# A change to a kernel

A Trainium2 kernel in raw Bass. Each change is traced through the code before it is run; then its result is given, and at the end why.

## The inputs

From the reference program:

~~~python
kernel_name = 'mk_hybrid_d1_jaxref_r8_7be352'
~~~

The reference program's inputs, by name, type and shape:

~~~text
L0_attn_a_x: float32 [2, 512, 256]
L0_attn_a_qkv: float32 [256, 768]
L0_attn_a_o_proj: float32 [256, 256]
L0_attn_a_gamma: float32 [256]
L0_attn_a_beta: float32 [256]
L0_attn_b_D_param: float32 [256]
L0_attn_b_log_dt: float32 [256]
L0_attn_b_A_real_log: float32 [256, 8]
L0_attn_b_A_imag: float32 [256, 8]
L0_attn_b_C_re: float32 [256, 8]
L0_attn_b_C_im: float32 [256, 8]
L0_ffn_gate_w: float32 [256, 768]
L0_ffn_up_w: float32 [256, 768]
L0_ffn_down_w: float32 [768, 256]
L0_ffn_gate_scale: float32 [768]
L0_ffn_up_scale: float32 [768]
L0_ffn_down_scale: float32 [256]
~~~

## The kernel

This version passes the check below. Parts that the changes do not touch are left out, as marked.

~~~python
from contextlib import ExitStack
import numpy as np
import concourse.bass as bass
from concourse import mybir
F32 = mybir.dt.float32
F16 = mybir.dt.float16
BF16 = mybir.dt.bfloat16
U32 = mybir.dt.uint32
I32 = mybir.dt.int32
ALU = mybir.AluOpType
ACT = mybir.ActivationFunctionType
AX_X = mybir.AxisListType.X
P = 128
# ... lines 14 to 24 left out
def hybrid_layer(nc, x, qkv, o_proj, gamma, beta, d_param, log_dt, a_real_log, a_imag, c_re, c_im,
                 gate_w, up_w, down_w, gate_scale, up_scale, down_scale, out):
    B, S, H = x.shape
    KEY = qkv.shape[1] // 3
    I = gate_w.shape[1]
    N = a_imag.shape[1]
    T = S // P
    C = H // P
    M = I // P
    K = B * T
    HN = C * N
    assert KEY == H and C == 2 and T == 4 and B == 2 and H * 2 == 512
    ctx = ExitStack()
    with ctx:
        def sb(name, shape, dt=F32):
            return ctx.enter_context(nc.sbuf_tensor(name, shape, dt))
        def sem(name):
            return ctx.enter_context(nc.semaphore(name))
        x_in = sb("x_in", [P, K, H])
        x_plus = sb("x_plus", [P, K, H])
        x1 = sb("x1", [P, K, H])
        x2 = sb("x2", [P, K, H])
        x3 = x_plus
        x4 = x_in
        normed = sb("normed", [P, K, H])
        h_rows = sb("h_rows", [P, T, H])
        scaled_down = sb("scaled_down", [P, K, H])
        qkv_sb = sb("qkv_sb", [P, C, 3 * KEY])
        wo_sb = sb("wo_sb", [P, C, H])
        w_turned = sb("w_turned", [P, 3, C, H])
        wqk = sb("wqk", [P, C, H])
        wvo = sb("wvo", [P, C, H])
        xn_cols = sb("xn_cols", [P, B, C, S])
        g_cols = sb("g_cols", [P, B, C, S])
        v_rows = sb("v_rows", [P, B, T, H])
        probs = sb("probs", [P, 2, S])
        probs_cols = sb("probs_cols", [P, 2, S])
        neg_max = sb("neg_max", [P, K])
        row_sum = sb("row_sum", [P, K])
        inv_sum = sb("inv_sum", [P, K])
        gate_raw = sb("gate_raw", [P, C, I])
        up_raw = sb("up_raw", [P, C, I])
        down_raw = sb("down_raw", [P, M, H])
# ... lines 68 to 72 left out
        down16 = sb("down16", [P, M, H], BF16)
        largest = sb("largest", [P, 4])
        beyond = sb("beyond", [P, 4])
        down_scale_all = sb("down_scale_all", [P, H])
        ident = sb("ident", [P, P])
# ... lines 78 to 81 left out
        neg_half = sb("neg_half", [P, K])
# ... lines 83 to 89 left out
        stats = sb("stats", [P, 4, K, 6])
        mean_var = sb("mean_var", [P, 4, K, 2])
        var_eps = sb("var_eps", [P, 5, K])
        rstd = sb("rstd", [P, 5, K])
        one_rstd = sb("one_rstd", [P, K])
        std = sb("std", [P, K])
        mean_rstd = sb("mean_rstd", [P, 4, K])
        neg_mean_rstd = sb("neg_mean_rstd", [P, 4, K])
        neg_x_plus = sb("neg_x_plus", [P, K])
# ... lines 99 to 104 left out
        FUSED = 4
        fused = sb("fused", [P, FUSED, S])
        f_head = sb("f_head", [P, M, S], F16)
        f_tail = sb("f_tail", [P, M, S], F16)
        s4d_in = sb("s4d_in", [P, 4, HN])
        e_in = sb("e_in", [P, HN + C])
        s4d = sb("s4d", [P, 40, HN + C])
        two_k = sb("two_k", [P, HN + C], I32)
        taps = sb("taps", [P, 2, C])
        taps_all = sb("taps_all", [P, 2, H])
# ... lines 115 to 121 stand in the diff
        a_loaded, c_loaded = sem("a_loaded"), sem("c_loaded")
# ... lines 123 to 129 stand in the diff
        scales_turned, scales_ready = sem("scales_turned"), sem("scales_ready")
        dve_step = sem("dve_step")
        stats_ready = [sem(f"stats_ready{n}") for n in range(4)]
        rstd_ready = [sem(f"rstd_ready{n}") for n in range(4)]
        shift_ready = [sem(f"shift_ready{n}") for n in range(4)]
        std_ready, z2_ready, conv_ready = sem("std_ready"), sem("z2_ready"), sem("conv_ready")
        z_ready, z_by_act, z_turned = sem("z_ready"), sem("z_by_act"), sem("z_turned")
        xn_by_act, xn_by_dve = sem("xn_by_act"), sem("xn_by_dve")
        w_turned_pe, w_turned_ready = sem("w_turned_pe"), sem("w_turned_ready")
        wqk_made, wvo_made, wqk_ready, wvo_ready = sem("wqk_made"), sem("wvo_made"), sem("wqk_ready"), sem("wvo_ready")
# ... lines 140 to 144 left out
        attn_made, x1_ready = sem("attn_made"), sem("x1_ready")
# ... lines 146 to 149 left out
        grid_ready, gate_up_ready, down_ready = sem("grid_ready"), sem("gate_up_ready"), sem("down_ready")
        down_rounded = sem("down_rounded")
# ... lines 152 to 158 left out
        tanh_in, tanh_out, trig_in, trig_out, magnitude_ready, taps_ready = sem("tanh_in"), sem("tanh_out"), sem("trig_in"), sem("trig_out"), sem("magnitude_ready"), sem("taps_ready")
# ... lines 160 to 187 left out
        BANK_WT, BANK_WQK, BANK_WVO, BANK_PARAMS, BANK_SCALES, BANK_NORMS = [4, 5, 3], 2, 3, 7, 4, 5
        BANK_Z = [[0, 1], [4, 5]]
        BANK_G = [[6, 7], [0, 1]]
        BANK_V = [[2, 3], [4, 5]]
        BANK_S, BANK_PT, BANK_O = [6, 7], [2, 3], [0, 1]
# ... lines 193 to 197 left out
        BANK_H, BANK_GATE, BANK_UP, BANK_DOWN = [4, 5], [6, 2], [7, 3], [0, 1]
# ... lines 199 to 203 left out
        def _(sp):
            def load_x(n):
                sp.dma_start(x_in[:, 2 * n:2 * n + 2, :], x_tiles[:, 2 * n:2 * n + 2, :]).then_inc(x_loaded[n], 16)
            def load_chunks(to, array, loaded):
                sp.dma_start(to, array.rearrange("(c p) n -> p c n", p=P)).then_inc(loaded, 16)
            def load_rows(to, vectors, loaded):
                at = 0
                for vector in vectors:
                    n = vector.shape[0] // P
                    sp.dma_start(to[at:at + n, :], vector.rearrange("(m p) -> m p", p=P)).then_inc(loaded, 16)
# ... lines 214 to 216 left out
            load_x(1)
            load_chunks(qkv_sb[:, :, KEY:2 * KEY], qkv[:, KEY:2 * KEY], k_loaded)
            load_rows(param_rows, (gamma, beta, log_dt, d_param), params_loaded)
            load_chunks(qkv_sb[:, :, 2 * KEY:], qkv[:, 2 * KEY:], v_loaded)
            load_x(2)
            load_x(3)
            load_chunks(wo_sb[:], o_proj, wo_loaded)
            load_rows(scale_rows, (gate_scale, up_scale), scales_loaded)
            load_chunks(gate_raw[:], gate_w, w_loaded[0])
# ... lines 226 to 237 stand in the diff
                sp.wait_ge(x4_by_pool, k + 2)
                store(slice(k, k + 2))
            sp.wait_ge(x4_by_dve, 2)
            store(slice(T, T + 2))
            for t in (2, 3):
                sp.wait_ge(x4_by_dve, t + 1)
                store(slice(T + t, T + t + 1))
            sp.wait_ge(out_stored, 16 * 5)
        @block.gpsimd
        def _(pool):
# ... lines 248 to 252 left out
            step(pool.memset(ident[:], 0.0))
            pool.affine_select(out=ident[:], in_=ident[:], compare_op=ALU.not_equal, fill=1.0, base=0,
# ... lines 255 to 259 left out
            def inverse_std(n, k, count=1, twice=False, negative_mean=False, with_std=False):
                pool.wait_ge(stats_ready[n], k + count)
                factor, eps = (1.0 + EPS, EPS * EPS) if twice else (1.0, EPS)
                mark(pool.tensor_scalar(var_eps[:, n, k:k + count], mean_var[:, n, k:k + count, 1], factor, eps, ALU.mult, ALU.add))
                if negative_mean:
                    mark(pool.tensor_scalar(mean_rstd[:, n, k:k + count], mean_var[:, n, k:k + count, 0], -1.0, 1.0,
                                            ALU.mult, ALU.mult))
                settle()
                power = pool.tensor_tensor(rstd[:, n, k:k + count], var_eps[:, n, k:k + count], neg_half[:, 0:count], ALU.pow)
                power.then_inc(rstd_ready[n], count)
                if not negative_mean:
                    return
                pool.wait_ge(rstd_ready[n], k + count)
                if with_std:
                    pool.tensor_tensor(std[:, k:k + count], var_eps[:, n, k:k + count], rstd[:, n, k:k + count],
                                       ALU.mult).then_inc(std_ready, count)
                pool.tensor_tensor(neg_mean_rstd[:, n, k:k + count], mean_rstd[:, n, k:k + count],
                                   rstd[:, n, k:k + count], ALU.mult).then_inc(shift_ready[n], count)
# ... lines 278 to 286 left out
            def taps_begin():
                pool.wait_ge(c_loaded, 32)
                pool.wait_ge(magnitude_ready, 1)
                pool.wait_ge(trig_out, 1)
                product(17, at(14), at(16))
                product(19, at(12), at(12))
                settle()
                mark(pool.tensor_scalar(at(18), at(17), 1.0, 1.0, ALU.add, ALU.mult))
                mark(pool.tensor_scalar(at(19), at(19), -2.0, 1.0, ALU.mult, ALU.mult))
                settle()
                product(22, at(18), at(11))
                settle()
                product(20, at(18), at(19))
                product(24, ci, at(22))
                settle()
                product(21, at(20), at(17), ALU.add)
                product(23, cr, at(22))
                settle()
                product(25, cr, at(21))
                product(26, ci, at(21))
                mark(pool.tensor_scalar(at(35), at(21), 1.0, 1.0, ALU.add, ALU.mult))
                settle()
            def taps_middle():
                product(25, at(25), at(24), ALU.subtract)
                product(26, at(23), at(26), ALU.add)
                settle()
                product(30, at(25), decay)
                product(31, at(26), omega)
                product(33, at(25), omega)
                product(34, at(26), decay)
                settle()
                product(32, at(31), at(30), ALU.subtract)
                product(34, at(33), at(34), ALU.add)
                settle()
                product(33, at(32), at(29))
                product(34, at(34), at(29))
                settle()
                product(35, at(35), at(33))
                product(36, at(34), at(22))
                settle()
                product(37, at(35), at(36), ALU.add)
                settle()
            def taps_end():
                parts = [s4d[:, n, 0:HN].rearrange("p (c n) -> p c n", c=C) for n in (33, 37)]
                width = N
                while width > 1:
                    width //= 2
                    for part in parts:
                        mark(pool.tensor_tensor(part[:, :, 0:width], part[:, :, 0:width], part[:, :, width:2 * width], ALU.add))
                    settle()
                mark(pool.tensor_scalar(s4d[:, 38, 0:C], parts[0][:, :, 0], 2.0, 1.0, ALU.mult, ALU.mult))
                settle()
                pool.tensor_tensor(taps[:, 0, :], s4d[:, 38, 0:C], d_params, ALU.add)
                pool.tensor_scalar(taps[:, 1, :], parts[1][:, :, 0], 2.0, 1.0, ALU.mult, ALU.mult).then_inc(taps_ready, 1)
            def constants():
# ... lines 342 to 349 left out
                pool.tensor_copy(ident16[:], ident[:]).then_inc(consts_ready, 1)
# ... lines 351 to 358 left out
            def round_weight(w, rounded, ready):
# ... lines 360 to 363 left out
                for part in pieces:
                    last = pool.tensor_tensor(flat(rounded)[:, part], lifted[w][:, part], grid[w][:, part], ALU.subtract)
                last.then_inc(ready, 1)
# ... lines 367 to 375 left out
            for k in range(0, T, 2):
                inverse_std(0, k, 2, twice=True)
            constants()
            for k in range(T, K, 2):
                inverse_std(0, k, 2, twice=True, negative_mean=True)
            round_weight(0, gate16, gate_up_ready)
            x_plus_scales()
            angle_squares()
            round_weight(1, up16, gate_up_ready)
            def tail(s, m):
                j = part_of(s, m)
                pool.wait_ge(f_head_ready, j + 1)
                pool.tensor_tensor(f_of(f_tail, j), fused_of(j), f_of(f_head, j), ALU.subtract).then_inc(f_tail_by_pool, 1)
            def add_x1(k):
                pool.wait_ge(down_read, k + 1)
                pool.tensor_tensor(x2[:, k, :], scaled_down[:, k, :], x1[:, k, :], ALU.add).then_inc(x2_by_pool, 1)
            def add_x3(k):
                pool.wait_ge(down_read, K + k + 1)
# ... lines 394 to 411 stand in the diff
                pool.tensor_scalar(down16[:, m, :], down_q[:, m, :], bound[:, 6, m:m + 1], 1.0, ALU.mult,
                                   ALU.mult).then_inc(down_ready, 1)
# ... lines 414 to 426 stand in the diff
            tail(2, 4)
            for t in range(T):
                lag_tap(t)
# ... lines 430 to 442 stand in the diff
            inverse_std(3, 6, 2, negative_mean=True)
            tail(4, 2)
            for k in range(T):
                add_x3(k)
            tail(5, 2)
        @block.scalar
        def _(act):
            def turned(w):
                act.wait_ge(w_turned_pe, w + 1)
                act.activation(w_turned[:, w, :, :].rearrange("p c n -> p (c n)"), psum[:, BANK_WT[w], :],
                               ACT.Copy).then_inc(w_turned_ready, 1)
            def xn_chunk(b):
                act.wait_ge(params_ready, 1)
                act.wait_ge(z_turned, C * b + 1)
                act.activation(xn_cols[:, b, 0, :], psum[:, BANK_Z[b][0], :], ACT.Identity, scale=gammas[:, 0:1],
                               bias=betas[:, 0:1]).then_inc(xn_by_act, 1)
            def g_part(b):
                act.wait_ge(g_made, C * b + 1)
                act.activation(g_cols[:, b, 0, :], psum[:, BANK_G[b][0], :], ACT.Copy,
                               scale=float(KEY) ** -0.5).then_inc(g_by_act, 1)
            def v_part(b):
                act.wait_ge(v_made, 2 * b + 1)
                act.activation(v_rows[:, b, 0:2, :].rearrange("p t n -> p (t n)"), psum[:, BANK_V[b][0], :],
                               ACT.Copy).then_inc(v_by_act, 1)
            act.dma_start(e_in[:, 0:HN].rearrange("p (c n) -> p c n", c=C),
                          a_real_log.rearrange("(c p) n -> p c n", p=P)).then_inc(a_loaded, 16)
            with nc.allow_non_contiguous_dma(reason="256 time steps, one per partition"):
# ... lines 470 to 477 left out
            act.activation(wqk[:].rearrange("p c n -> p (c n)"), psum[:, BANK_WQK, :], ACT.Copy).then_inc(wqk_ready, 1)
            xn_chunk(0)
            turned(2)
            for k in range(T, K):
# ... lines 482 to 486 left out
            act.activation(wvo[:].rearrange("p c n -> p (c n)"), psum[:, BANK_WVO, :], ACT.Copy).then_inc(wvo_ready, 1)
# ... lines 488 to 494 left out
            act.activation(scales[:], psum[:, BANK_SCALES, 0:2 * M], ACT.Copy).then_inc(scales_ready, 1)
# ... lines 496 to 506 left out
            def exp_scores(k):
# ... lines 508 to 511 left out
                act.activation(probs[:, k % 2, 0:W], psum[:, BANK_S[k % 2], 0:W], ACT.Exp,
                               bias=neg_max[:, k:k + 1], accum_out=row_sum[:, k:k + 1]).then_inc(probs_ready, 1)
            def copy_probs(k):
                W = P * (k % T + 1)
                act.wait_ge(probs_turned, k + 1)
                if k >= 2:
                    act.wait_ge(attn_made, k - 1)
                act.activation(probs_cols[:, k % 2, 0:W], psum[:, BANK_PT[k % 2], 0:W],
                               ACT.Copy).then_inc(probs_cols_ready, 1)
            def copy_h(s):
                for c in range(C):
                    act.wait_ge(h_turned, C * s + c + 1)
                    act.activation(h_head[:, c, cols(s)], psum[:, BANK_H[c], cols(s)], ACT.Copy).then_inc(h_head_ready, 1)
# ... lines 525 to 529 left out
            copy_probs(0)
            v_part(1)
            for k in range(T):
                add_norm(k)
            for k in range(2, K):
                exp_scores(k)
                copy_probs(k - 1)
                if k < 2 + T:
                    add_norm(k + 2)
                if k == 6:
# ... lines 540 to 547 stand in the diff
                if u >= 2:
                    act.wait_ge(fused_ready, u - 1)
                act.activation(gated[:, u % 2, cols(s)], psum[:, BANK_GATE[m % 2], cols(s)], ACT.Silu,
                               scale=gate_scales[:, m:m + 1]).then_inc(gated_ready, 1)
            def head(s, m):
                j = part_of(s, m)
                act.wait_ge(fused_ready, unit(s, PARTS[j][1][-1]) + 1)
                act.activation(f_of(f_head, j), fused_of(j), ACT.Copy).then_inc(f_head_ready, 1)
            def z_rows(k):
                act.wait_ge(shift_ready[2], k + 1)
                act.activation(normed[:, k, :], x2[:, k, :], ACT.Identity, scale=rstd[:, 2, k:k + 1],
# ... lines 559 to 564 stand in the diff
            normalise(1, 3)
            gate(0, 2)
            head(0, 0)
            gate(0, 3)
            gate(0, 4)
            head(0, 2)
            copy_h(1)
            gate(0, 5)
# ... lines 573 to 578 stand in the diff
            head(1, 0)
            gate(1, 3)
            normalise(1, 6)
# ... lines 582 to 603 stand in the diff
            head(2, 4)
            normalise(3, 2)
            normalise(3, 3)
            head(2, 5)
            copy_h(3)
            gate(3, 0)
            gate(3, 1)
            head(3, 0)
            gate(3, 2)
            head(3, 1)
            z_rows(4)
            z_rows(5)
            gate(3, 3)
            head(3, 2)
            z_rows(6)
            z_rows(7)
            gate(3, 4)
            head(3, 3)
            put_mean_back(0)
            put_mean_back(1)
            gate(3, 5)
            head(3, 4)
            normalise(3, 4)
            normalise(3, 5)
            head(3, 5)
            copy_h(4)
            gate(4, 0)
            gate(4, 1)
            gate(4, 2)
            head(4, 0)
            gate(4, 3)
# ... lines 635 to 638 left out
            gate(4, 4)
            head(4, 2)
            gate(4, 5)
            copy_h(5)
            gate(5, 0)
            head(4, 4)
            for m in range(1, 4):
                gate(5, m)
                if m % 2 == 0:
                    head(5, m - 2)
            gate(5, 4)
            head(5, 2)
            head(5, 4)
            gate(5, 5)
            head(5, 5)
        @block.vector
        def _(dve):
# ... lines 656 to 679 left out
            def xn_chunk(b):
                dve.wait_ge(params_ready, 1)
                dve.wait_ge(z_turned, C * b + 2)
                dve.tensor_scalar(xn_cols[:, b, 1, :], psum[:, BANK_Z[b][1], :], gammas[:, 1:2], betas[:, 1:2],
                                  ALU.mult, ALU.add).then_inc(xn_by_dve, 1)
            def g_chunk(b):
                dve.wait_ge(g_made, C * b + 2)
                dve.tensor_scalar(g_cols[:, b, 1, :], psum[:, BANK_G[b][1], :], float(KEY) ** -0.5, None,
                                  ALU.mult).then_inc(g_by_dve, 1)
            def v_half(b):
                dve.wait_ge(v_made, 2 * b + 2)
                dve.tensor_copy(v_rows[:, b, 2:4, :].rearrange("p t n -> p (t n)"),
                                psum[:, BANK_V[b][1], :]).then_inc(v_by_dve, 1)
# ... lines 693 to 709 left out
            def exp_times_dt():
                dve.wait_ge(omega_loaded, 16)
                for c in range(C):
                    dt = s4d[:, 7, HN + c:HN + c + 1]
                    cs = slice(N * c, N * c + N)
                    dve.tensor_scalar(s4d[:, 8, cs], s4d[:, 7, cs], dt, -1.0, ALU.mult, ALU.mult)
                    mark(dve.tensor_scalar(s4d[:, 13, cs], s4d_in[:, 1, cs], dt, None, ALU.mult))
                settle()
# ... lines 718 to 731 left out
            halves = [slice(M * H // 2 * n, M * H // 2 * (n + 1)) for n in range(2)]
            def lift_down():
                dve.wait_ge(grid_ready, 3)
                for part in halves:
                    mark(dve.tensor_tensor(flat(down_raw)[:, part], flat(down_raw)[:, part], grid[2][:, part], ALU.add))
            def lower_down():
                settle()
                for part in halves:
                    last = dve.tensor_tensor(flat(down_q)[:, part], flat(down_raw)[:, part], grid[2][:, part], ALU.subtract)
                last.then_inc(down_rounded, 1)
            def largest_weight(w):
                rounded = (gate16, up16, down_q)[w]
                mark(dve.tensor_reduce(largest[:, w:w + 1], flat(rounded), AX_X, ALU.max, apply_absolute_value=True))
            def mark_beyond():
                settle()
                step(dve.tensor_reduce(largest[:, 3:4], largest[:, 0:3], AX_X, ALU.max))
                dve.tensor_scalar(beyond[:, 0:1], largest[:, 3:4], FP8_LARGEST, None, ALU.is_gt).then_inc(beyond_ready, 1)
            def void_beyond():
                dve.wait_ge(beyond_summed, 1)
                dve.tensor_scalar(beyond[:, 1:2], psum[:, BANK_H[0], 0:1], 0.0, 3e38, ALU.is_gt,
                                  ALU.mult).then_inc(beyond_read, 1)
                dve.wait_ge(beyond_read, 1)
                step(dve.tensor_scalar(beyond[:, 2:3], beyond[:, 1:2], 3e38, None, ALU.mult))
                step(dve.tensor_tensor(beyond[:, 3:4], beyond[:, 2:3], beyond[:, 2:3], ALU.subtract))
                step(dve.tensor_scalar(down_scale_all[:], down_scale_all[:], beyond[:, 3:4], None, ALU.add))
            def read_norms():
                dve.wait_ge(norms_made, 1)
                mark(dve.tensor_scalar(bound[:, 0, :], psum[:, BANK_NORMS, 0:M], 2.26, 5e-4, ALU.mult, ALU.add))
                dve.tensor_scalar(bound[:, 1, :], psum[:, BANK_NORMS, M:2 * M], 2.26, 5e-4, ALU.mult,
# ... lines 761 to 771 left out
            def fit_powers():
                dve.wait_ge(bound_ready, 1)
                step(dve.tensor_scalar(bound[:, 5, :].bitcast(U32), bound[:, 4, :].bitcast(U32), 0x7F800000, None, ALU.bitwise_and))
                step(dve.tensor_scalar(bound[:, 6, :], bound[:, 5, :], 2.0**-80, 2.0**-14, ALU.max, ALU.mult))
                step(dve.reciprocal(bound[:, 7, :], bound[:, 6, :]))
                dve.tensor_tensor(up_scales_fit[:], up_scales, bound[:, 7, :], ALU.mult).then_inc(fit_ready, 1)
            def h_tails(s):
                for c in range(C):
                    dve.wait_ge(h_head_ready, C * s + c + 1)
                    dve.tensor_tensor(h_tail[:, c, cols(s)], psum[:, BANK_H[c], cols(s)], h_head[:, c, cols(s)],
                                      ALU.subtract).then_inc(h_tail_ready, 1)
            def row_max(k):
                dve.wait_ge(scores_made, k + 1)
                dve.tensor_reduce(neg_max[:, k:k + 1], psum[:, BANK_S[k % 2], 0:P * (k % T + 1)], AX_X, ALU.max,
                                  negate=True).then_inc(max_ready, 1)
            def attention_out(k):
# ... lines 788 to 791 left out
                dve.scalar_tensor_tensor(out=x1[:, k, :], in0=psum[:, BANK_O[k % 2], 0:H], scalar=inv_sum[:, k:k + 1],
                                         in1=x_plus[:, k, :], op0=ALU.mult, op1=ALU.add).then_inc(x1_ready, 1)
                dve.wait_ge(x1_ready, k + 1)
                tile_stats(1, [k], x1)
            first_stats(0)
            normalise((0, 1))
            first_stats(2)
            exp_reduce()
            normalise((2, 3))
# ... lines 801 to 840 stand in the diff
                k, t = j % K, j % T
                dve.wait_ge(down_made, j // 2 + 1)
                dve.tensor_tensor(scaled_down[:, k, :], psum[:, BANK_DOWN[t // 2], H * (t % 2):H * (t % 2) + H],
                                  down_scale_all[:], ALU.mult).then_inc(down_read, 1)
            def add_x1(k):
                dve.wait_ge(down_read, k + 1)
                dve.tensor_tensor(x2[:, k, :], scaled_down[:, k, :], x1[:, k, :], ALU.add).then_inc(x2_by_dve, 1)
            def x2_stats(first):
                dve.wait_ge(x2_by_dve, first // 2 + 1)
# ... lines 850 to 856 stand in the diff
                    dve.wait_ge(z2_ready, k + 1)
                    dve.scalar_tensor_tensor(out=x2_lag[:, t, :] if b else x3[:, k, :], in0=taps_all[:, 0, :],
                                             scalar=std[:, k:k + 1], in1=normed[:, k, :], op0=ALU.add,
                                             op1=ALU.mult).then_inc(conv_ready if b else x3_ready, 1)
            def x3_stats(first):
                if first < T:
                    dve.wait_ge(x3_ready, first + 2)
                else:
                    dve.wait_ge(x3_by_pool, first - T + 2)
                tile_stats(3, [first, first + 1], x3)
            def add_x3(k):
                dve.wait_ge(down_read, K + k + 1)
                dve.scalar_tensor_tensor(out=x4[:, k, :], in0=scaled_down[:, k, :], scalar=mean_var[:, 2, k, 0:1],
                                         in1=x3[:, k, :], op0=ALU.add, op1=ALU.add).then_inc(x4_by_dve, 1)
            def fuse(s, m):
# ... lines 872 to 876 left out
                dve.scalar_tensor_tensor(out=fused_at(s, m), in0=psum[:, BANK_UP[m % 2], cols(s)],
                                         scalar=up_scales_fit[:, m:m + 1], in1=gated[:, u % 2, cols(s)],
                                         op0=ALU.mult, op1=ALU.mult).then_inc(fused_ready, 1)
            def tail(s, m):
                j = part_of(s, m)
                dve.wait_ge(f_head_ready, j + 1)
                dve.tensor_tensor(f_of(f_tail, j), fused_of(j), f_of(f_head, j), ALU.subtract).then_inc(f_tail_by_dve, 1)
            def scale_down(ffn, first, count=2):
                for k in range(first, first + count):
                    ffn_scale(K * ffn + k)
            fuse(0, 0)
            fuse(0, 1)
            fuse(0, 2)
            tail(0, 0)
            fuse(0, 3)
# ... lines 892 to 928 stand in the diff
            scale_down(0, 4, 4)
            add_x1(5)
            fuse(3, 0)
            add_x1(7)
            x2_stats(4)
            fuse(3, 1)
            tail(3, 0)
            x2_stats(6)
# ... lines 937 to 945 stand in the diff
            h_tails(4)
            x3_stats(6)
            fuse(4, 0)
            scale_down(1, 0)
            fuse(4, 1)
            fuse(4, 2)
            scale_down(1, 2)
            tail(4, 0)
            fuse(4, 3)
            fuse(4, 4)
            h_tails(5)
            fuse(4, 5)
            fuse(5, 0)
            tail(4, 4)
# ... lines 960 to 962 left out
            tail(5, 0)
# ... lines 964 to 967 left out
            tail(5, 4)
            fuse(5, 5)
            tail(5, 5)
# ... lines 971 to 974 left out
        def _(pe):
            def column(bank, start, width):
                return psum[:, bank, start:start + width]
            pe.wait_ge(ident_ready, 1)
            def warm_up(times):
                for n in range(times):
                    pe.transpose(column(BANK_NORMS, 0, P), ident[:], ident[:])
            warm_up(WARM_UP)
            def turn_w(w, loaded):
                pe.wait_ge(loaded, 16)
                for kc in range(C):
                    for c in range(C):
                        last = pe.transpose(column(BANK_WT[w], kc * H + c * P, P),
                                            qkv_sb[:, c, w * KEY + kc * P:w * KEY + kc * P + P], ident[:])
                last.then_inc(w_turned_pe, 1)
            def fold(bank, left, right):
                for c in range(C):
                    for kc in range(C):
                        last = pe.matmul(column(bank, c * H, H), w_turned[:, left, kc, c * P:c * P + P], right(kc),
                                         start=(kc == 0), stop=(kc == C - 1))
                return last
            def turn_z(b, tiles=range(T)):
                for t in tiles:
                    pe.wait_ge(z_by_act if b else z_ready, t + 1)
                    for c in range(C):
                        turned = pe.transpose(column(BANK_Z[b][c], t * P, P), normed[:, T * b + t, c * P:c * P + P], ident[:])
                        if t == T - 1:
                            turned.then_inc(z_turned, 1)
            def make_g(b):
                pe.wait_ge(xn_by_act, b + 1)
                pe.wait_ge(xn_by_dve, b + 1)
                for j in range(C):
                    for c in range(C):
                        last = pe.matmul(column(BANK_G[b][j], 0, S), wqk[:, c, j * P:j * P + P], xn_cols[:, b, c, :],
                                         start=(c == 0), stop=(c == C - 1))
                    last.then_inc(g_made, 1)
            def make_v(b):
                for t in range(T):
                    for c in range(C):
                        last = pe.matmul(column(BANK_V[b][t // 2], H * (t % 2), H), xn_cols[:, b, c, t * P:t * P + P],
                                         wvo[:, c, :], start=(c == 0), stop=(c == C - 1))
                    if t % 2:
                        last.then_inc(v_made, 1)
# ... lines 1018 to 1021 left out
            pe.transpose(column(BANK_PARAMS, 0, 4 * C), param_rows[:], ident[0:4 * C, 0:4 * C]).then_inc(params_turned, 1)
# ... lines 1023 to 1033 left out
            def scores(k):
# ... lines 1035 to 1045 left out
                for j in range(C):
                    pe.matmul(column(BANK_S[k % 2], 0, W), g_cols[:, b, j, i * P:i * P + P], xn_cols[:, b, j, 0:W],
                              start=(j == 0), stop=(j == C - 1))
                pe.matmul(column(BANK_S[k % 2], i * P, P), ident16[:], mask[:], start=False, stop=True,
                          skip_group_check=True).then_inc(scores_made, 1)
            def turn_probs(k):
# ... lines 1052 to 1057 left out
                for t in range(k % T + 1):
                    last = pe.transpose(column(BANK_PT[k % 2], t * P, P), probs[:, k % 2, t * P:t * P + P], ident[:])
                last.then_inc(probs_turned, 1)
            def attend(k):
                b, i = tile_of[k]
                pe.wait_ge(probs_cols_ready, k + 1)
                if k == T:
                    pe.wait_ge(v_by_act, 2)
                    pe.wait_ge(v_by_dve, 2)
                if k >= 2:
                    pe.wait_ge(x1_ready, k - 1)
                for t in range(i + 1):
                    last = pe.matmul(column(BANK_O[k % 2], 0, H), probs_cols[:, k % 2, t * P:t * P + P],
                                     v_rows[:, b, t, :], start=(t == 0), stop=(t == i))
                last.then_inc(attn_made, 1)
            def channel_norms():
                pe.wait_ge(squares_ready, 2)
                pe.wait_ge(v_by_dve, 2)
                for w in range(2):
                    for m in range(M):
                        for c in range(C):
                            last = pe.matmul(column(BANK_NORMS, M * w + m, 1), square[w][:, c * I + m * P:c * I + m * P + P],
                                             ones16[:, 0:1], start=(c == 0), stop=(c == C - 1))
                last.then_inc(norms_made, 1)
            def turn_h(s, tiles, last=True):
# ... lines 1083 to 1088 left out
                for c in range(C):
                    for k in tiles:
                        turned = pe.transpose(column(BANK_H[c], k % T * P, P), h_rows[:, k % T, c * P:c * P + P], ident[:])
                    if last:
# ... lines 1093 to 1099 left out
            pe.transpose(column(BANK_SCALES, 0, 2 * M), scale_rows[:], ident[0:2 * M, 0:2 * M]).then_inc(scales_turned, 1)
            make_g(1)
            scores(1)
            turn_probs(0)
            pe.wait_ge(scales_ready, 1)
            make_v(1)
            for k in range(2, K):
                scores(k)
                attend(k - 2)
                turn_probs(k - 1)
                if k == 4:
                    channel_norms()
            pe.wait_ge(norms_read, 1)
# ... lines 1113 to 1119 stand in the diff
                for part, ready in ((h_head, h_head_ready), (h_tail, h_tail_ready)):
                    for c in range(C):
                        if m == 0 and w is gate16:
                            pe.wait_ge(ready, s * C + (c + 1))
                        last = pe.matmul(column(bank, cols(s).start, width), w[:, c, m * P:m * P + P], part[:, c, cols(s)],
                                         start=(part is h_head and c == 0), stop=(part is h_tail and c == C - 1))
                last.then_inc(made, 1)
            def gate_up(s, m):
                u = unit(s, m)
                if u >= 2:
                    pe.wait_ge(gated_ready, u - 1)
                project(s, m, gate16, BANK_GATE[m % 2], gate_made)
                if u >= 2:
                    pe.wait_ge(fused_ready, u - 1)
                project(s, m, up16, BANK_UP[m % 2], up_made)
            down_read_before = {2: 4, 3: 8, 4: 10, 5: 12}
            def down(s, m):
                j = part_of(s, m)
                if PARTS[j][2] == "pool":
                    pe.wait_ge(f_tail_by_pool, tails_by("pool", j))
                else:
# ... lines 1141 to 1148 stand in the diff
                    t = k % T
                    for part in (f_head, f_tail):
                        last = pe.matmul(column(BANK_DOWN[t // 2], H * (t % 2), H), part[:, m, t * P:t * P + P],
                                         down16[:, m, :], start=(m == 0 and t % 2 == 0 and part is f_head),
# ... lines 1153 to 1169 stand in the diff
            gate_up(1, 1)
            down(0, 4)
            down(0, 5)
            for m in range(2, 5):
                gate_up(1, m)
            down(1, 0)
            down(1, 1)
            gate_up(1, 5)
            turn_h(2, (4, 5), last=False)
            turn_h(2, (6, 7))
            down(1, 2)
            down(1, 3)
            gate_up(2, 0)
            down(1, 4)
# ... lines 1184 to 1190 stand in the diff
            turn_h(3, (0, 1), last=False)
            down(2, 3)
            turn_h(3, (2, 3))
            down(2, 4)
            down(2, 5)
            for m in range(M):
                gate_up(3, m)
                if m >= 3:
                    down(3, m - 3)
# ... lines 1200 to 1203 left out
            for m in range(4):
                gate_up(4, m)
            gate_up(4, 4)
# ... lines 1207 to 1209 left out
            gate_up(4, 5)
            gate_up(5, 0)
            down(4, 2)
            down(4, 3)
            gate_up(5, 1)
            down(4, 4)
            down(4, 5)
            for m in range(2, 5):
                gate_up(5, m)
            down(5, 0)
            down(5, 1)
            gate_up(5, 5)
# ... lines 1222 to 1225 left out
def kernel(L0_attn_a_x, L0_attn_a_qkv, L0_attn_a_o_proj, L0_attn_a_gamma, L0_attn_a_beta, L0_attn_b_D_param,
# ... lines 1227 to 1235 left out
    for name, value in zip(_INS, given):
        array = np.ascontiguousarray(value)
        arrays[f"in_{name}"] = array
        aps.append(nc.dram_tensor(f"in_{name}", array.shape, mybir.dt.from_np(array.dtype), kind="ExternalInput").ap())
    out = nc.dram_tensor("out", arrays["in_x"].shape, F32, kind="ExternalOutput").ap()
# ... lines 1241 to 1243 left out
~~~

## The check

Each version is built for the chip and then run in the instruction-level simulator with its race detector on. The run must end, and the outputs must be finite and agree with the reference within bounds. A version can fail by a data race, a semaphore race, a deadlock, NaN or inf, wrong values, a read of memory that it has not written, or a refusal by the build. The simulator fills memory that was never written with NaN and refuses most reads of bytes that still belong to an earlier tile. The race detector takes semaphore waits and drains, with what follows from them, as order. Queue order serves between TensorE's matmuls and transposes, except in the row-tile case below; on another engine it does not order a compute instruction's write after an earlier compute instruction's read, whatever the distance. It also counts as data races, when nothing orders them, two engines on one PSUM bank and 32-partition quadrant, reads included; two matmuls from different row tiles of one tiling mode into one bank and quadrant; and two Pool instructions in which different Q7 cores both read or both write the same 16 partitions, the cores being counted from each operand's start partition. A wait on an engine's compute instruction covers its earlier compute instructions. Most reads of SBUF or PSUM bytes last written under another tensor's name are refused, padding included.

## Change 1, to the kernel above

~~~diff
--- before.py
+++ after.py
@@ -115,7 +115,6 @@
         x_lag = sb("x_lag", [P, T, H])
         x2_lag = sb("x2_lag", [P, T, H])
         psum = ctx.enter_context(nc.psum_tensor("psum", [P, 8, 512], F32))
-        taps_dram = nc.dram_tensor("taps_dram", (2, H), F32)
         x_loaded = [sem(f"x_loaded{n}") for n in range(K // 2)]
         q_loaded, k_loaded, v_loaded, wo_loaded = sem("q_loaded"), sem("k_loaded"), sem("v_loaded"), sem("wo_loaded")
         params_loaded, scales_loaded = sem("params_loaded"), sem("scales_loaded")
@@ -123,7 +122,7 @@
         angle_ready, omega_loaded = sem("angle_ready"), sem("omega_loaded")
         w_loaded = [sem("gate_loaded"), sem("up_loaded"), sem("down_loaded")]
         down_scale_loaded = sem("down_scale_loaded")
-        taps_stored, taps_loaded, out_stored = sem("taps_stored"), sem("taps_loaded"), sem("out_stored")
+        taps_spread, taps_loaded, out_stored = sem("taps_spread"), sem("taps_loaded"), sem("out_stored")
         pool_step = sem("pool_step")
         ident_ready, consts_ready = sem("ident_ready"), sem("consts_ready")
         params_turned, params_ready = sem("params_turned"), sem("params_ready")
@@ -226,12 +225,6 @@
             load_chunks(up_raw[:], up_w, w_loaded[1])
             load_chunks(down_raw[:], down_w, w_loaded[2])
             sp.dma_start(down_scale_all[:], down_scale.partition_broadcast(P)).then_inc(down_scale_loaded, 16)
-            sp.wait_ge(taps_ready, 1)
-            with nc.allow_non_contiguous_dma(reason="256 taps, one per partition"):
-                for k in range(2):
-                    sp.dma_start(taps_dram.ap()[k].rearrange("(c p) -> p c", p=P), taps[:, k, :]).then_inc(taps_stored, 16)
-            sp.wait_ge(taps_stored, 32)
-            sp.dma_start(taps_all[:], taps_dram.ap().partition_broadcast(P)).then_inc(taps_loaded, 16)
             def store(tiles):
                 sp.dma_start(out_tiles[:, tiles, :], x4[:, tiles, :]).then_inc(out_stored, 16)
             for k in (0, 2):
@@ -394,18 +387,19 @@
                 pool.wait_ge(x3_whole, k + 1)
                 pool.tensor_tensor(x4[:, k, :], scaled_down[:, k, :], x3[:, k, :], ALU.add).then_inc(x4_by_pool, 1)
             def lag_tap(t):
-                pool.wait_ge(taps_loaded, 16)
+                pool.wait_ge(taps_loaded, 1)
                 pool.wait_ge(z2_ready, t + 1)
                 mark(pool.tensor_tensor(x_lag[:, t, :], normed[:, t, :], taps_all[:, 1, :], ALU.mult))
             def add_lag(t):
                 pool.wait_ge(conv_ready, t + 1)
                 pool.tensor_tensor(x3[:, T + t, :], x2_lag[:, t, :], x_lag[:, t, :], ALU.add).then_inc(x3_by_pool, 1)
+            taps_begin()
             inverse_std(1, 0, 2, negative_mean=True)
-            taps_begin()
+            taps_middle()
             pool.wait_ge(bound_squared, 1)
             pool.tensor_tensor(bound[:, 4, :], bound[:, 3, :], pos_half[:], ALU.pow).then_inc(bound_ready, 1)
             inverse_std(1, 2, 2, negative_mean=True)
-            taps_middle()
+            taps_end()
             pool.wait_ge(fit_ready, 1)
             pool.wait_ge(down_rounded, 1)
             for m in range(M):
@@ -414,13 +408,12 @@
             inverse_std(1, T, 2, negative_mean=True)
             tail(0, 2)
             inverse_std(1, T + 2, 2, negative_mean=True)
-            taps_end()
             add_x1(0)
             inverse_std(2, 0, 2, negative_mean=True, with_std=True)
             tail(1, 2)
-            inverse_std(3, 0, 2, negative_mean=True)
             add_x1(2)
             inverse_std(2, 2, 2, negative_mean=True, with_std=True)
+            inverse_std(3, 0, 2, negative_mean=True)
             tail(2, 1)
             tail(2, 3)
             inverse_std(3, 2, 2, negative_mean=True)
@@ -430,13 +423,13 @@
             add_x1(4)
             add_x1(6)
             inverse_std(2, 4, 2, negative_mean=True, with_std=True)
-            tail(3, 1)
-            inverse_std(2, 6, 2, negative_mean=True, with_std=True)
             settle()
             add_lag(0)
             add_lag(1)
+            inverse_std(2, 6, 2, negative_mean=True, with_std=True)
+            tail(3, 1)
+            inverse_std(3, 4, 2, negative_mean=True)
             tail(3, 3)
-            inverse_std(3, 4, 2, negative_mean=True)
             add_lag(2)
             add_lag(3)
             tail(3, 4)
@@ -540,8 +533,8 @@
                     normalise(1, 0)
                     normalise(1, 1)
             copy_h(0)
+            copy_probs(K - 1)
             act.activation(silu_table[:], params[:, 0:1], ACT.Silu)
-            copy_probs(K - 1)
             def gate(s, m):
                 u = unit(s, m)
                 act.wait_ge(gate_made, u + 1)
@@ -559,6 +552,10 @@
                                bias=neg_mean_rstd[:, 2, k:k + 1]).then_inc(z2_ready, 1)
             def put_mean_back(k):
                 act.activation(x3[:, k, :], x3[:, k, :], ACT.Identity, bias=mean_var[:, 2, k, 0:1]).then_inc(x3_whole, 1)
+            def spread_taps():
+                act.wait_ge(taps_spread, 1)
+                act.activation(taps_all[:].rearrange("p k h -> p (k h)"), psum[:, BANK_DOWN[1], :],
+                               ACT.Copy).then_inc(taps_loaded, 1)
             gate(0, 0)
             gate(0, 1)
             normalise(1, 2)
@@ -573,6 +570,7 @@
             gate(1, 0)
             head(0, 4)
             gate(1, 1)
+            spread_taps()
             normalise(1, 4)
             normalise(1, 5)
             gate(1, 2)
@@ -582,22 +580,22 @@
             normalise(1, 7)
             gate(1, 4)
             head(1, 2)
-            z_rows(0)
-            z_rows(1)
             gate(1, 5)
             head(1, 4)
             copy_h(2)
+            z_rows(0)
+            z_rows(1)
             gate(2, 0)
             gate(2, 1)
             head(2, 0)
             gate(2, 2)
             head(2, 1)
+            z_rows(2)
+            z_rows(3)
+            gate(2, 3)
+            head(2, 2)
             normalise(3, 0)
             normalise(3, 1)
-            gate(2, 3)
-            head(2, 2)
-            z_rows(2)
-            z_rows(3)
             gate(2, 4)
             head(2, 3)
             gate(2, 5)
@@ -801,40 +799,36 @@
             dve.wait_ge(params_turned, 1)
             dve.tensor_copy(params[:], psum[:, BANK_PARAMS, 0:4 * C]).then_inc(params_ready, 1)
             exp_finish()
-            exp_times_dt()
             xn_chunk(0)
             first_stats(T)
             first_stats(T + 2)
+            exp_times_dt()
             reduce_angle()
             weight_grid(0)
             g_chunk(0)
             weight_grid(1)
             xn_chunk(1)
             weight_grid(2)
+            lift_down()
+            row_max(0)
             v_half(0)
-            row_max(0)
+            lower_down()
             g_chunk(1)
             row_max(1)
-            lift_down()
+            dve.wait_ge(gate_up_ready, 1)
+            largest_weight(0)
             magnitude()
             v_half(1)
             for k in range(2, K):
                 row_max(k)
-                if k == 2:
-                    lower_down()
-                if k == 3:
-                    dve.wait_ge(gate_up_ready, 1)
-                    largest_weight(0)
-                if k == 6:
-                    dve.wait_ge(gate_up_ready, 2)
-                    largest_weight(1)
                 if k == 5:
                     read_norms()
                     bound_gate_up()
+                if k == K - 1:
+                    fit_powers()
                 attention_out(k - 2)
+            h_tails(0)
             attention_out(K - 2)
-            h_tails(0)
-            fit_powers()
             attention_out(K - 1)
             dve.wait_ge(down_scale_loaded, 16)
             def ffn_scale(j):
@@ -850,7 +844,7 @@
                 dve.wait_ge(x2_by_pool, first // 2 + 1)
                 tile_stats(2, [first, first + 1], x2)
             def convolve(first):
-                dve.wait_ge(taps_loaded, 16)
+                dve.wait_ge(taps_loaded, 1)
                 for k in (first, first + 1):
                     b, t = tile_of[k]
                     dve.wait_ge(std_ready, k + 1)
@@ -892,37 +886,39 @@
             fuse(0, 4)
             h_tails(1)
             fuse(0, 5)
+            dve.wait_ge(gate_up_ready, 2)
+            largest_weight(1)
             fuse(1, 0)
             tail(0, 4)
-            dve.wait_ge(down_rounded, 1)
-            largest_weight(2)
             fuse(1, 1)
             scale_down(0, 0)
             add_x1(1)
             fuse(1, 2)
-            mark_beyond()
-            x2_stats(0)
             tail(1, 0)
             fuse(1, 3)
+            x2_stats(0)
             fuse(1, 4)
             fuse(1, 5)
             tail(1, 4)
             h_tails(2)
-            convolve(0)
-            x3_stats(0)
+            dve.wait_ge(down_rounded, 1)
+            largest_weight(2)
+            mark_beyond()
             fuse(2, 0)
             scale_down(0, 2)
             add_x1(3)
+            convolve(0)
             fuse(2, 1)
             x2_stats(2)
             tail(2, 0)
+            x3_stats(0)
             fuse(2, 2)
-            void_beyond()
             fuse(2, 3)
             convolve(2)
             x3_stats(2)
             tail(2, 2)
             fuse(2, 4)
+            void_beyond()
             fuse(2, 5)
             tail(2, 5)
             h_tails(3)
@@ -937,9 +933,9 @@
             fuse(3, 2)
             convolve(4)
             fuse(3, 3)
+            x3_stats(4)
             tail(3, 2)
             convolve(6)
-            x3_stats(4)
             fuse(3, 4)
             fuse(3, 5)
             tail(3, 5)
@@ -1113,7 +1109,6 @@
             turn_h(0, (0, 1))
             turn_probs(K - 1)
             attend(K - 2)
-            attend(K - 1)
             pe.wait_ge(gate_up_ready, 2)
             def project(s, m, w, bank, made):
                 width = cols(s).stop - cols(s).start
@@ -1141,8 +1136,10 @@
                     pe.wait_ge(f_tail_by_dve, tails_by("dve", j))
                 if s == 0:
                     pe.wait_ge(down_ready, m + 1)
-                if m == 0 and s <= 1:
+                if m == 0 and s == 0:
                     pe.wait_ge(x1_ready, K)
+                elif m == 0 and s == 1:
+                    pe.wait_ge(taps_loaded, 1)
                 elif m == 0:
                     pe.wait_ge(down_read, down_read_before[s])
                 for k in SUBS[s][1]:
@@ -1153,17 +1150,28 @@
                                          stop=(m == M - 1 and part is f_tail), skip_group_check=True)
                     if m == M - 1 and t % 2:
                         last.then_inc(down_made, 1)
+            def spread_taps():
+                pe.wait_ge(taps_ready, 1)
+                pe.wait_ge(x1_ready, K)
+                for k in range(2):
+                    for c in range(C):
+                        last = pe.matmul(column(BANK_DOWN[1], k * H + c * P, P), taps[:, k, c:c + 1].to_broadcast([P, P]),
+                                         ident[:], start=True, stop=True)
+                last.then_inc(taps_spread, 1)
             def sum_beyond():
                 pe.wait_ge(beyond_ready, 1)
                 pe.wait_ge(h_tail_ready, 3 * C)
                 pe.matmul(column(BANK_H[0], 0, 1), ones[:], beyond[:, 0:1], start=True, stop=True).then_inc(beyond_summed, 1)
-            for m in range(4):
+            gate_up(0, 0)
+            attend(K - 1)
+            for m in range(1, 4):
                 gate_up(0, m)
             turn_h(1, (2, 3))
             gate_up(0, 4)
             down(0, 0)
             down(0, 1)
             gate_up(0, 5)
+            spread_taps()
             gate_up(1, 0)
             down(0, 2)
             down(0, 3)
@@ -1184,7 +1192,7 @@
             down(1, 5)
             for m in range(1, M):
                 gate_up(2, m)
-                if m == 1:
+                if m == 3:
                     sum_beyond()
                 if m >= 3:
                     down(2, m - 3)
~~~

### Trace

1. The diff in order.
 - Declarations: `taps_dram` goes; `taps_stored` becomes `taps_spread`.
 - Sync queue: the DRAM round trip of the taps goes.
 - Pool: `lag_tap` waits `taps_loaded` at 1; `taps_begin/middle/end` move earlier; `inverse_std(3,0,2)`, `tail(3,1)`, `inverse_std(2,6,2)`, `inverse_std(3,4,2)` and `add_lag` are reordered.
 - ACT: `copy_probs(K-1)` goes before the Silu load; new `spread_taps` copies bank 1 to `taps_all`; `z_rows` and `normalise(3,..)` shift.
 - DVE: `exp_times_dt`, `lift_down`, `lower_down`, `row_max(0)`, `largest_weight`, `fit_powers`, `h_tails(0)`, `mark_beyond`, `void_beyond`, `convolve` and some stats shift.
 - PE: `attend(K-1)` follows `gate_up(0,0)`; new `spread_taps` into `BANK_DOWN[1]`; `down(1,0)` waits `taps_loaded`; `sum_beyond` moves to m == 3.

2. Values of the new product. `pe.matmul(column(BANK_DOWN[1], k * H + c * P, P), taps[:, k, c:c + 1].to_broadcast([P, P]), ident[:], start=True, stop=True)`. By the Trainium skill's TensorE page a matmul gives `lhsT.T @ rhs`, so out[m, n] = sum over p of taps[p,k,c]·ident[p,n] = taps[n,k,c] on every row m. Starts are 0, 128, 256, 384: all 512 columns of bank 1, one bank, fp32. `taps_all[:].rearrange("p k h -> p (k h)")` is [128, 512] and takes them in the same order, channel c*128+n. This equals the old broadcast.

3. Do four `start=True` matmuls in one bank damage each other? The Trainium skill's PSUM page says `first_mm` clears bits over the bank, not data. Each group is a single matmul, so nothing later accumulates on it. Both operands are fp32 in SBUF, partitions 0 to 127; the zero step is in the free dimension, dim 0 still steps partitions. Legal by what is stated.

4. Who writes the operands? `taps[:, 1, :]` carries `.then_inc(taps_ready, 1)`, and `taps[:, 0, :]` is the instruction before it on Pool, which the wait covers. `ident` was waited for by `pe.wait_ge(ident_ready, 1)`.

5. Bank 1 before and after. The last earlier user is `attend(7)`, bank O[1] = 1, read by `attention_out(7)`, which increments `x1_ready` to 8; `spread_taps` has `pe.wait_ge(x1_ready, K)`. Subset 0 holds tiles 0 and 1 (`down_read_before` gives 4 reads before subset 2, and `turn_h(1, (2, 3))`), so `down(0,..)` uses bank 0 only and may straddle the spread. The first writer of bank 1 afterwards is `down(1,0)`, with `pe.wait_ge(taps_loaded, 1)` after ACT's read. Its `start` at t = 2 clears the bits set by the spread. No conflict.

6. `taps_loaded` now has one increment of 1; Pool, DVE and PE all wait at 1. `taps_spread` has one increment and one wait. No 16 is left over for it.

7. Can the spread block PE for ever? It needs `taps_end` on Pool, preceded by `magnitude_ready`, `trig_out`, stats 1 for tiles 0 to 3, and `bound_squared` (DVE at k = 5). Those stats come from `attention_out(0..3)`, k = 2 to 5. None needs PE past `spread_taps`. ACT reaches its own `spread_taps` after `gate(1,1)`; PE issues the spread before `gate_up(1,0)`. No cycle.

8. `taps_begin` now precedes `inverse_std(1,0,2)`, and ACT's `normalise(1,0)` at k == 6 needs the latter. Would `trig_out` lie behind that on ACT? From k == 6 to the Silu load the printed ACT lines hold no trig; its place is in lines left out earlier. `magnitude()` stands before the DVE loop and now behind `gate_up_ready` 1, which Pool's `round_weight(0)` gives before `taps_begin`. No cycle is visible.

9. `fit_powers` at k = 7 waits `bound_ready`, Pool's power after `taps_middle` and `bound_squared`; both are reachable by k = 5. `row_max(7)` is already issued, so ACT and PE continue.

10. `gate_up(0,0)` before `attend(7)`: it writes banks 6 and 7, lately scores(6) and scores(7). Is `exp_scores(7)` finished? `project` waits `h_head_ready` 1 and 2, which ACT gives in `copy_h(0)`, behind `exp_scores(7)`; `h_tail_ready` comes from DVE behind `row_max(7)`. Both reads are covered. `gate_up(0,1)` uses banks 2 and 3, the PT banks; it follows `attend(7)`, whose `probs_cols_ready` 8 covers `copy_probs(7)`. Closed.

11. Progress there: PE runs `turn_h(0)`, `turn_probs(7)`, `attend(6)`, then `gate_up(0,0)`. ACT runs `copy_h(0)`, then `copy_probs(7)`. DVE runs `attention_out(5)`, `h_tails(0)`, then `attention_out(6)`, whose `attn_made` is already in PE's queue before the gate. `attend(7)` needs `x1_ready` 6, from `attention_out(5)`. No cycle.

12. Early DVE moves. `lift_down` keeps `wait_ge(grid_ready, 3)`; `lower_down` begins with `settle()`, so the marked lifts are complete. `row_max(0)` before `v_half(0)` needs scores(0) in bank 6, while V(0) sits in banks 2 and 3; no printed dependence runs from scores(0) to `v_by_dve`. PE's exact order there is left out. `largest_weight` results are settled in `mark_beyond`; `largest_weight(1)` has its own wait at 2, and `largest_weight(2)` has `down_rounded`.

13. Beyond chain: `mark_beyond` precedes `fuse(2,0)`; PE's `sum_beyond` follows `gate_up(2,3)`; `void_beyond` follows `fuse(2,4)`. PE needs `h_tail_ready` 6, from `h_tails(2)` before `mark_beyond`; that also covers reads of bank 4. The next writer of bank 4 is `turn_h(3)`; its opening waits are left out, but it still follows `sum_beyond` as before.

14. Subset 2 walk. `x2_stats(0)` after `fuse(1,3)` needs Pool `add_x1(0)`, from `scale_down(0,0)`. Pool `inverse_std(2,0,2)` then frees ACT `z_rows(0..1)`, before `gate(2,0)`. DVE `fuse(2,0)`, `scale_down(0,2)` (PE `down(1,5)` after `gate_up(2,0)`), `convolve(0)`: z2 is 2, std is 2. `x2_stats(2)` follows `fuse(2,1)` and needs Pool `add_x1(2)`, which now precedes `inverse_std(3,0,2)`. `z_rows(2..3)` follow `head(2,1)`; `x3_stats(0)` frees `inverse_std(3,0,2)` and `normalise(3,0)`, placed after `head(2,2)`; `fuse(2,2)` and `fuse(2,3)` need only gates before it. Consistent.

15. Subset 3 walk. Pool `add_lag(0)` needs `conv_ready` 1: `convolve(4)` after `fuse(3,2)`, needing `z_rows(4..5)`, after ACT `head(3,1)`, fed by Pool `inverse_std(2,4,2)` just before. Then `inverse_std(2,6,2)` has `x2_stats(6)`, issued before `fuse(3,2)`. `tail(3,1)` follows `head(3,1)`; PE wants it at `down(3,1)`, after `gate_up(3,4)`, so `fuse(3,3)` is not held. `x3_stats(4)` needs `x3_by_pool` 2, then `inverse_std(3,4,2)` before `tail(3,3)`. `convolve(6)` needs `z_rows(6..7)`, after `head(3,2)`. No cycle. `settle()` still stands between the lag products and `add_lag`. Pool's tail order 0,2; 1,2; 2,1; 2,3; 2,4; 3,1; 3,3; 3,4; 4,2; 5,2 is kept, so the counts hold.

16. Weighing: the riskiest new access is the spread through bank 1, closed by `pe.wait_ge(x1_ready, K)` before and `pe.wait_ge(taps_loaded, 1)` after. The second is `gate_up(0,0)` on the score banks, closed by the `h_head_ready` wait. What stays open is only in lines left out (trig placement, early PE order). The forecast is a pass.

Verdict before the run: it passes the check (chance of passing: 84 in 100).

### Result

The version passed the check. It also gave the right result on a Trainium2 chip.

## Why change 1 passed

A near version deadlocked:

~~~text
DeadlockException: Deadlock detected!
simulate(): machine quiescent with 40 timeline(s) still parked — deadlock:
  core 0 I-1004: parked on SemWait { wait: SyncWait { sync_type: semaphore, id: 189, ant_name: Some("gated_ready"), wait_mode: sem_ge_imm, wait_value: Some(12), wait_reg: None }, receive_overhead_ns: 11 }
  core 0 I-1675: parked on SemWait { wait: SyncWait { sync_type: semaphore, id: 119, ant_name: Some("taps_loaded"), wait_mode: sem_ge_imm, wait_value: Some(1), wait_reg: None }, receive_overhead_ns: 29 }
~~~

From that version to this one:

~~~diff
--- before.py
+++ after.py
@@ -571,4 +571,5 @@
             head(0, 4)
             gate(1, 1)
+            spread_taps()
             normalise(1, 4)
             normalise(1, 5)
@@ -581,5 +582,4 @@
             head(1, 2)
             gate(1, 5)
-            spread_taps()
             head(1, 4)
             copy_h(2)
~~~

The easiest place to break is where ACT copies the spread taps. PE's `down(1, 0)` now stops at `elif m == 0 and s == 1:` / `pe.wait_ge(taps_loaded, 1)`. Only ACT's `spread_taps()` gives that increment, so everything ahead of that call on ACT must be reachable without PE work behind `down(1, 0)`.

PE issues `gate_up(1, 1)`, then `gate_up(1, m)` for m = 2 to 4, then `down(1, 0)`, `down(1, 1)` and only then `gate_up(1, 5)`. In this version ACT calls `spread_taps()` right after `gate(1, 1)`, whose matmuls come before `down(1, 0)`. The wait can therefore be met.

The near version made the call after `gate(1, 5)`. That gate waits `gate_made` from `gate_up(1, 5)`, which stands behind `down(1, 0)` on PE, and that waits for `taps_loaded`: a cycle. The message fits. One instruction is parked on `taps_loaded` at 1, likely PE's first matmul of `down(1, 0)`. Another is parked on `gated_ready` at 12, likely DVE's `fuse(1, 5)`, whose wait is in left-out lines; the twelfth gate is `gate(1, 5)` at six per subset. The message names no engines.

The rule comes from the code and the message: a blocking wait holds up what its engine issues after it. Bank 1 itself is kept by `pe.wait_ge(x1_ready, K)` before the spread and the `taps_loaded` wait after it.

The trace in hindsight. The forecast was right. Step 5 quoted the deciding wait, `pe.wait_ge(taps_loaded, 1)`, but used it only against a bank conflict. Step 7 noted that ACT's call follows `gate(1,1)` and that the spread precedes `gate_up(1,0)`, which closes `taps_spread`. It did not follow `taps_loaded` back to PE, where `down(1, 0)` stands ahead of `gate_up(1, 5)`, so the cycle of the near version was not tested. The reasons therefore cover the main risk in part.

Steps 8 and 12 rested on left-out lines, for the trig on ACT and PE's early order. Step 13 left the opening waits of `turn_h` unseen. The passed check settles these doubts for the simulator, and the chip run gave the right result.

To carry over. When a new cross-engine handoff adds a blocking wait on an in-order queue, check that everything ahead of the signalling instruction on the other engine is fed by work issued before that wait, not after it.
